# LSTM recurrence: where the carried cell state is produced and how it is handed to the next step

A Trainium2 kernel in raw Bass, reviewed for correctness before it was run.

## The reference

~~~python
import numpy as np
import jax
import jax.numpy as jnp
def _softmax(x, axis=-1):
    return jax.nn.softmax(x, axis=axis)
def _gelu(x):
    return jax.nn.gelu(x, approximate=True)
def _silu(x):
    return jax.nn.silu(x)
def _sigmoid(x):
    return jax.nn.sigmoid(x)
def _layernorm(x, axis=-1, eps=1e-05):
    m = jnp.mean(x, axis=axis, keepdims=True)
    v = jnp.var(x, axis=axis, keepdims=True)
    return (x - m) / jnp.sqrt(v + eps)
def _scatter_add(tgt, idx, src, axis=0):
    return tgt.at[idx].add(src)
def _segment_sum(src, seg, n):
    return jax.ops.segment_sum(src, seg, n)
kernel_name = 'mk_cond_resid_d1_seqx_r2_bba3f0'
def setup_inputs(seed: int=0):
    np.random.seed(seed)
    _w = jnp.asarray
    def _rec_inputs():
        import jax
        import jax.numpy as jnp
        _rk = jax.random.key(seed)
        x = -0.000125 + 0.9999 * jax.random.normal(jax.random.fold_in(_rk, 1), (16, 512, 512), jnp.float32)
        _lenS = 512 - jax.random.randint(jax.random.fold_in(_rk, 7), (16,), 0, max(1, 512 // 4) + 1, jnp.int32)
        _lenS2 = 512 - jax.random.randint(jax.random.fold_in(_rk, 8), (16,), 0, max(1, 512 // 4) + 1, jnp.int32)
        cond_1024 = -0.00493535 + 1.00056 * jax.random.normal(jax.random.fold_in(_rk, 11), (16, 512), jnp.float32)
        return (x, cond_1024)
    x, cond_1024 = _rec_inputs()
    def _L0_cond_setup():
        import jax, jax.numpy as jnp
        import numpy as np
        import math
        N, T, D, H = (64, 256, 512, 512)
        key = jax.random.key(seed)
        k1, k2, k3, k4 = jax.random.split(key, 4)
        x = jax.random.normal(k1, (N, T, D), dtype=jnp.float32)
        h0 = jax.random.normal(k2, (N, H), dtype=jnp.float32)
        Wx = jax.random.normal(k3, (D, 4 * H), dtype=jnp.float32) / math.sqrt(D)
        Wh = jax.random.normal(k4, (H, 4 * H), dtype=jnp.float32) / math.sqrt(H)
        b = jnp.zeros((4 * H,), dtype=jnp.float32)
        return {'x': x, 'h0': h0, 'Wx': Wx, 'Wh': Wh, 'b': b}
    _L0_cond_all = _L0_cond_setup()
    _L0_cond_in = {k: v for k, v in _L0_cond_all.items() if k in ('Wx', 'Wh', 'b')}
    del _L0_cond_all
    return {'x': x, 'cond_1024': cond_1024, 'L0_cond_Wx': _L0_cond_in['Wx'], 'L0_cond_Wh': _L0_cond_in['Wh'], 'L0_cond_b': _L0_cond_in['b']}
def reference(x, cond_1024, L0_cond_Wx, L0_cond_Wh, L0_cond_b):
    import jax
    import jax.numpy as jnp
    def _L0_cond_ref(x, h0, Wx, Wh, b):
        import jax, jax.numpy as jnp
        import numpy as np
        import math
        N, T, D, H = (64, 256, 512, 512)
        Hdim = h0.shape[1]
        xW = jnp.einsum('ntd,dg->ntg', x, Wx) + b
        def step(carry, xw_t):
            prev_h, prev_c = carry
            a = xw_t + prev_h @ Wh
            i = jax.nn.sigmoid(a[:, :Hdim])
            f = jax.nn.sigmoid(a[:, Hdim:2 * Hdim])
            o = jax.nn.sigmoid(a[:, 2 * Hdim:3 * Hdim])
            g = jnp.tanh(a[:, 3 * Hdim:])
            next_c = f * prev_c + i * g
            next_h = o * jnp.tanh(next_c)
            return ((next_h, next_c), next_h)
        c0 = jnp.zeros_like(h0)
        _, hs = jax.lax.scan(step, (h0, c0), jnp.swapaxes(xW, 0, 1))
        return jnp.swapaxes(hs, 0, 1)
    x = x + _L0_cond_ref(x, cond_1024, L0_cond_Wx, L0_cond_Wh, L0_cond_b)
    return x
_drawn_inputs = setup_inputs
def setup_inputs(seed=0):
    import zlib
    import numpy as np
    out = dict(_drawn_inputs(seed))
    spreads = {'L0_cond_b': (0.0, 0.1)}
    factors = {}
    for name, (base, spread) in spreads.items():
        noise = np.random.default_rng([zlib.crc32(name.encode()), seed]).standard_normal(out[name].shape)
        drawn = base * np.exp(spread * noise) if base else spread * noise
        out[name] = jnp.asarray(drawn.astype(out[name].dtype))
    for name, factor in factors.items():
        out[name] = (out[name] * factor).astype(out[name].dtype)
    return out
~~~

## The kernel before

This version passed the check below.

~~~python
from contextlib import ExitStack
import concourse.bass as bass
from concourse import mybir
ALU = mybir.AluOpType
ACT = mybir.ActivationFunctionType
AX = mybir.AxisListType
F32 = mybir.dt.float32
F16 = mybir.dt.float16
BF16 = mybir.dt.bfloat16
I32 = mybir.dt.int32
TINY = 2.0 ** -60
H_SCALE = 2.0 ** 13
G, Q, C, B = 4, 4, 4, 16
NG = 2
CHUNK = 16
QUARTER = 4
QUARTERS = CHUNK // QUARTER
PE_LOW = 3
LATE_PAIRS = {0: 4, 5: 5, 6: 6, 9: 7}
GATE_ORDER = (3, 1, 0, 2)
def lstm_kernel(nc, x, h0, wx, wh, bias, out):
    P, T = out.shape[0], out.shape[1]
    F = C * B
    CHUNKS = T // CHUNK
    HALF = CHUNK // 2
    GL = 256
    assert P == 128 and T % CHUNK == 0 and CHUNKS >= 2 and x.shape[1] == T // 2
    with ExitStack() as ctx:
        def sb(name, shape, dt):
            return ctx.enter_context(nc.sbuf_tensor(name, shape, dt))
        def psum(name, shape, dt):
            return ctx.enter_context(nc.psum_tensor(name, shape, dt))
        def sem(name):
            return ctx.enter_context(nc.semaphore(name))
        w32 = {k: sb(f"{k}32", [128, C, NG * Q, GL], F32) for k in ("wx", "wh")}
        w_high = {k: sb(f"{k}_high", [128, C, NG * Q, GL], F16) for k in ("wx", "wh")}
        w_low = {k: sb(f"{k}_low", [128, C, NG * Q, GL], F16) for k in ("wx", "wh")}
        b_rows = sb("b_rows", [128, NG, GL], F32)
        h0_feat = sb("h0_feat", [128, C, B], F32)
        ones = sb("ones", [128, 128], F32)
        ones_16 = sb("ones_16", [128, 128], BF16)
        diagonal = sb("diagonal", [128, 128], I32)
        minus_unit = sb("minus_unit", [128, 128], F16)
        wx_units = [sb(f"wx_unit{k}", [128, 128], F32) for k in range(2)]
        w_tops = sb("w_tops", [128, 2, C], F32)
        tops = sb("tops", [128, 3], F32)
        bounds = sb("bounds", [128, 3], F32)
        exponents = sb("exponents", [128, 3], I32)
        scale_bits = sb("scale_bits", [128, 3], I32)
        inverse_bits = sb("inverse_bits", [128, 3], I32)
        wx_scale, wh_scale, h0_scale = (scale_bits[:, n:n + 1].bitcast(F32) for n in range(3))
        wx_inverse, wh_inverse = (inverse_bits[:, n:n + 1].bitcast(F32) for n in range(2))
        half_scale = sb("half_scale", [128, 2], F32)
        top_scale = sb("top_scale", [128, 1], F32)
        one_gate = sb("one_gate", [128, 1], F32)
        h0_cap = sb("h0_cap", [128, 1], F32)
        factors = sb("factors", [128, 2], F32)
        h0_scaling = sb("h0_scaling", [128, 1], F32)
        step_inverse = sb("step_inverse", [128, 2], F32)
        mask_base = sb("mask_base", [128, 2], F32)
        x_tops = sb("x_tops", [128, QUARTERS + 1], F32)
        x_top = sb("x_top", [128, 1], BF16)
        x_bound = sb("x_bound", [128, 1], F32)
        x_exponent = sb("x_exponent", [128, 1], I32)
        x_scale_bits = sb("x_scale_bits", [128, 1], I32)
        acc_scale = sb("acc_scale", [128, 1], F32)
        acc_inverse = sb("acc_inverse", [128, 1], I32)
        first_inverse = sb("first_inverse", [128, 2], F32)
        scales = [sb(f"scales{i}", [128, 2], F32) for i in range(2)]
        masks = [sb(f"masks{i}", [128, 2], F32) for i in range(2)]
        x_ring = [sb(f"x_ring{i}", [128, CHUNK // 2, 2 * F], F32) for i in range(2)]
        x_halves = sb("x_halves", [128, CHUNK // 2, C, 2, 2 * B], F16)
        step_mask = sb("step_mask", [128, 2], F32)
        out_ring = [sb(f"out_ring{i}", [128, HALF, F], F32) for i in range(2)]
        h_halves = [sb(f"h_halves{i}", [128, C, 3, B], F16) for i in range(2)]
        h_feat = [sb(f"h_feat{i}", [128, C, B], F32) for i in range(2)]
        turned = [sb(f"turned{n}", [128, 8, 2, B], F32) for n in range(NG)]
        o_preact = [sb(f"o_preact{n}", [128, 2, B], F32) for n in range(NG)]
        gates = [[sb(f"gates{p}{n}", [128, 5, 2 * B], F32) for n in range(NG)] for p in range(2)]
        products = [sb(f"products{n}", [128, 2, 2 * B], F32) for n in range(NG)]
        acc = [psum(f"acc{p}", [128, NG, 512], F32) for p in range(2)]
        x_accs = psum("x_accs", [128, 2, NG, GL], F32)
        x_acc = [x_accs[:, i] for i in range(2)]
        mailbox = [psum(f"mailbox{n}", [128, 512], F32) for n in range(NG)]
        preact = [mailbox[n][:, 0:96].rearrange("p (k b) -> p k b", b=B) for n in range(NG)]
        cell = [mailbox[n][:, 128:128 + 2 * B] for n in range(NG)]
        wx_sums = mailbox[0][:, 256:260]
        x_sums = mailbox[1][:, 256:257]
        wh_sums = mailbox[0][:, 260:264]
        spare = mailbox[1][:, 0:512]
        rooms = [acc[p][:].rearrange("p b (q g) -> p b q g", g=GL) for p in range(2)]
        rooms.append(x_accs[:].rearrange("p b n g -> p b n g"))
        room_of = (0, 1, 2, 0, 1, 0)
        room_free = (0, 0, 0, 1, 2, 4)
        cell_tanh = [mailbox[n][:, 480:480 + 2 * B] for n in range(NG)]
        w_loaded = {k: [sem(f"{k}_loaded{c}") for c in range(C)] for k in ("wx", "wh")}
        b_loaded = sem("b_loaded")
        h0_loaded = sem("h0_loaded")
        x_loaded = [sem(f"x_loaded{i}") for i in range(2)]
        out_free = [sem(f"out_free{i}") for i in range(2)]
        ones_ready = sem("ones_ready")
        zeroed = sem("zeroed")
        dve_setup = sem("dve_setup")
        tops_ready = sem("tops_ready")
        sums_ready = sem("sums_ready")
        wx_scale_ready = sem("wx_scale_ready")
        wh_scale_ready = sem("wh_scale_ready")
        wx_high_done = sem("wx_high_done")
        wh_high_done = sem("wh_high_done")
        wx_low_done = sem("wx_low_done")
        wx_last_high = sem("wx_last_high")
        wx_last_low = sem("wx_last_low")
        diagonal_ready = sem("diagonal_ready")
        minus_ready = sem("minus_ready")
        units_ready = sem("units_ready")
        low_placed = sem("low_placed")
        wh_low_done = sem("wh_low_done")
        b_ready = sem("b_ready")
        x_tops_done = sem("x_tops_done")
        x_top_ready = sem("x_top_ready")
        x_sum_ready = sem("x_sum_ready")
        x_scale_ready = sem("x_scale_ready")
        scale_step = sem("scale_step")
        x_high_ready = sem("x_high_ready")
        x_ready = sem("x_ready")
        bias_placed = sem("bias_placed")
        x_summed = sem("x_summed")
        acc_filled = sem("acc_filled")
        mask_cleared = sem("mask_cleared")
        mask_ready = sem("mask_ready")
        acc_ready = sem("acc_ready")
        turned_ready = sem("turned_ready")
        preact_ready = sem("preact_ready")
        gates_ready = sem("gates_ready")
        o_preact_ready = [sem(f"o_preact_ready{n}") for n in range(NG)]
        products_ready = sem("products_ready")
        cell_ready = sem("cell_ready")
        cell_kept = sem("cell_kept")
        h_parts_ready = [sem(f"h_parts_ready{n}") for n in range(NG)]
        h_high_ready = sem("h_high_ready")
        h_feat_ready = sem("h_feat_ready")
        h_ready = sem("h_ready")
        out_ready = sem("out_ready")
        block = ctx.enter_context(nc.Block())
        @block.sync
        def _(sp):
            for c in range(C):
                sp.dma_start(w32["wx"][:, c, 0:Q], wx[:, c, 0:Q]).then_inc(w_loaded["wx"][c], 16)
            sp.dma_start(x_ring[0][:], x[:, 0:CHUNK // 2, :]).then_inc(x_loaded[0], 16)
            for c in range(C):
                sp.dma_start(w32["wh"][:, c, 0:Q], wh[:, c, 0:Q]).then_inc(w_loaded["wh"][c], 16)
            sp.dma_start(x_ring[1][:], x[:, CHUNK // 2:CHUNK, :]).then_inc(x_loaded[1], 16)
            for first in range(0, T, QUARTER):
                chunk, at = divmod(first, CHUNK)
                half, slot = divmod(at, HALF)
                sp.wait_ge(out_ready, first + QUARTER)
                sp.dma_start(out[:, first:first + QUARTER, :], out_ring[half][:, slot:slot + QUARTER]).then_inc(out_free[half], 16)
                if chunk + 2 < CHUNKS:
                    ahead = first // 2 + CHUNK
                    sp.dma_start(x_ring[chunk % 2][:, at // 2:at // 2 + QUARTER // 2], x[:, ahead:ahead + QUARTER // 2, :])\
                        .then_inc(x_loaded[chunk % 2], 16)
            for half in range(2):
                sp.wait_ge(out_free[half], 32 * CHUNKS + 1)
        @block.gpsimd
        def _(pool):
            pool.memset(ones[:], 1.0).then_inc(ones_ready, 1)
            pool.memset(ones_16[:], 1.0).then_inc(ones_ready, 1)
            pool.iota(diagonal[:], [[1, 128]], base=0, channel_multiplier=-1).then_inc(diagonal_ready, 1)
            for p in range(2):
                pool.memset(h_halves[p][:], 0.0).then_inc(zeroed, 1)
                for n in range(NG):
                    pool.memset(gates[p][n][:], 0.0).then_inc(zeroed, 1)
            for half in range(2):
                pool.memset(out_ring[half][:], 0.0).then_inc(out_free[half], 1)
            for parity in range(2):
                pool.memset(step_mask[:, parity:parity + 1], parity).then_inc(mask_cleared, 1)
            pool.wait_ge(mask_cleared, 2)
            for j in range(Q):
                for parity in range(2):
                    pool.memset(step_mask[32 * j:32 * j + B, parity:parity + 1], 1 - parity).then_inc(mask_ready, 1)
            pool.wait_ge(mask_ready, 2 * Q)
            for half in range(2):
                pool.wait_ge(out_free[half], 1)
            pool.wait_ge(units_ready, 2)
            for cols, scale in ((slice(0, 64), scale_bits[:, 0:1].bitcast(F32)), (slice(64, GL), half_scale[:, 0:1])):
                pool.tensor_scalar(w_high["wx"][:, C - 1, :, cols], w32["wx"][:, C - 1, :, cols], scale, None, ALU.mult)\
                    .then_inc(wx_last_high, 1)
            for t in range(T):
                pool.wait_ge(turned_ready, NG * t + 1)
                pool.tensor_tensor(o_preact[0][:], turned[0][:, 6:8, 0, :], turned[0][:, 6:8, 1, :], ALU.add)\
                    .then_inc(o_preact_ready[0], 1)
        @block.scalar
        def _(act):
            for c in range(C):
                act.dma_start(w32["wx"][:, c, Q:], wx[:, c, Q:]).then_inc(w_loaded["wx"][c], 16)
            act.dma_start(h0_feat[:], h0).then_inc(h0_loaded, 16)
            for c in range(C):
                act.dma_start(w32["wh"][:, c, Q:], wh[:, c, Q:]).then_inc(w_loaded["wh"][c], 16)
            act.dma_start(b_rows[:], bias).then_inc(b_loaded, 16)
            act.wait_ge(ones_ready, 2)
            act.activation(one_gate[:], ones[:, 0:1], ACT.Sigmoid)
            def high_of_w(k, n, c, done):
                act.activation(w_high[k][:, c, :, 0:64], w32[k][:, c, :, 0:64], ACT.Copy, scale=scale_bits[:, n:n + 1].bitcast(F32))
                act.activation(w_high[k][:, c, :, 64:GL], w32[k][:, c, :, 64:GL], ACT.Copy, scale=half_scale[:, n:n + 1])\
                    .then_inc(done, 1)
            def high_of_x(chunk, q):
                two = slice(QUARTER // 2 * q, QUARTER // 2 * (q + 1))
                act.activation(x_halves[:, two, :, 0, :], x_ring[chunk % 2][:, two, :].rearrange("p t (c b) -> p t c b", b=2 * B),
                               ACT.Copy, scale=scales[chunk % 2][:, 0:1]).then_inc(x_high_ready, 1)
            first_rescale = [act.alloc_register(f"first_rescale{k}") for k in range(2)]
            rescale = [act.alloc_register(f"rescale{k}") for k in range(2)]
            b_scale = [act.alloc_register(f"b_scale{p}") for p in range(2)]
            def place_bias(pair):
                act.activation(x_acc[pair % 2], b_rows[:], ACT.Copy, scale=b_scale[2 * pair // CHUNK % 2]).then_inc(bias_placed, 1)
            def fill(t):
                mask = masks[t // CHUNK % 2] if t > 0 else step_mask
                act.activation(acc[t % 2][:, :, 0:GL], x_acc[t // 2 % 2], ACT.Copy, scale=mask[:, t % 2:t % 2 + 1])\
                    .then_inc(acc_filled, 1)
            def take_low(k):
                c, n = divmod(k, NG)
                act.wait_ge(low_placed, k + 1)
                act.activation(w_low["wx"][:, c, n * Q:(n + 1) * Q].rearrange("p (b q) g -> p b q g", q=2), rooms[room_of[k]], ACT.Copy)\
                    .then_inc(wx_low_done, 1)
            act.wait_ge(wx_scale_ready, 1)
            high_of_w("wx", 0, 0, wx_high_done)
            high_of_w("wx", 0, 1, wx_high_done)
            take_low(0)
            high_of_w("wx", 0, 2, wx_high_done)
            take_low(1)
            take_low(2)
            take_low(3)
            act.wait_ge(b_loaded, 16)
            act.activation(b_rows[:, :, 64:GL], b_rows[:, :, 64:GL], ACT.Copy, scale=0.5).then_inc(b_ready, 1)
            act.wait_ge(wh_scale_ready, 1)
            high_of_w("wh", 1, 0, wh_high_done)
            take_low(4)
            act.wait_ge(x_loaded[0], 16)
            act.wait_ge(x_scale_ready, 1)
            high_of_x(0, 0)
            act.wait_ge(zeroed, 6)
            act.activation(h_halves[1][:, :, 1, :], h0_feat[:], ACT.Copy, scale=h0_scaling[:]).then_inc(h_high_ready, NG)
            for k in range(2):
                act.reg_load(first_rescale[k], first_inverse[0:1, k:k + 1].bitcast(I32))
                act.reg_load(rescale[k], step_inverse[0:1, k:k + 1].bitcast(I32))
            act.reg_load(b_scale[0], scales[0][0:1, 1:2].bitcast(I32))
            take_low(5)
            act.wait_ge(b_ready, 1)
            act.wait_ge(wx_low_done, 3)
            place_bias(0)
            high_of_w("wh", 1, 1, wh_high_done)
            high_of_w("wh", 1, 2, wh_high_done)
            act.wait_ge(mask_ready, 2 * Q)
            act.wait_ge(x_summed, 1)
            act.wait_ge(wx_low_done, 2 * PE_LOW)
            fill(0)
            high_of_w("wh", 1, 3, wh_high_done)
            place_bias(1)
            high_of_x(0, 1)
            for t in range(T):
                par = t % 2
                chunk, at = divmod(t, CHUNK)
                if t % 2 == 1 and t + 3 < T:
                    act.wait_ge(acc_filled, t + 1)
                    place_bias((t + 3) // 2)
                if t + 1 < T:
                    if t % 2 == 1:
                        act.wait_ge(x_summed, (t + 1) // 2 + 1)
                    fill(t + 1)
                def three_gates(n):
                    act.wait_ge(preact_ready, NG * t + n + 1)
                    act.activation(gates[par][n][:, 1:4, :], preact[n].rearrange("p (g c) b -> p g (c b)", c=2), ACT.Tanh,
                                   scale=(rescale if t > 0 else first_rescale)[0]).then_inc(gates_ready, 1)
                def last_gate(n):
                    act.wait_ge(o_preact_ready[n], t + 1)
                    act.activation(gates[par][n][:, 4, :], o_preact[n][:].rearrange("p c b -> p (c b)"), ACT.Sigmoid,
                                   scale=(rescale if t > 0 else first_rescale)[1]).then_inc(h_parts_ready[n], 1)
                def tanh_of_cell(n):
                    act.wait_ge(cell_ready, NG * t + n + 1)
                    act.activation(cell_tanh[n], cell[n], ACT.Tanh, scale=0.5)\
                        .then_inc(h_parts_ready[n], 1)
                three_gates(0)
                last_gate(0)
                three_gates(1)
                tanh_of_cell(0)
                last_gate(1)
                tanh_of_cell(1)
                if chunk == 0 and at in (0, 1):
                    high_of_x(chunk, at + 2)
                if at in (12, 13, 14, 15) and chunk + 1 < CHUNKS:
                    if at == 12:
                        act.wait_ge(x_scale_ready, chunk + 2)
                        act.reg_load(b_scale[(chunk + 1) % 2], scales[(chunk + 1) % 2][0:1, 1:2].bitcast(I32))
                        act.wait_ge(x_loaded[(chunk + 1) % 2], 16 + 16 * QUARTERS * ((chunk + 1) // 2))
                    high_of_x(chunk + 1, at - 12)
        @block.tensor
        def _(pe):
            def keep_busy(times):
                for _ in range(times):
                    pe.matmul(spare[:, 0:128], ones_16[:], ones_16[:], start=True, stop=True, skip_group_check=True)
            pe.wait_ge(ones_ready, 2)
            pe.wait_ge(w_loaded["wx"][2], 32)
            keep_busy(38)
            pe.wait_ge(tops_ready, 1)
            pe.matmul(wx_sums[:, 0:1], ones[:], tops[:, 0:1], start=True, stop=True).then_inc(sums_ready, 1)
            keep_busy(10)
            def place_low(k):
                c, n = divmod(k, NG)
                room = rooms[room_of[k]]
                if room_free[k] > 0:
                    pe.wait_ge(wx_low_done, room_free[k])
                for unit, cols in enumerate((slice(0, 64), slice(64, GL))):
                    for b in range(2):
                        q = n * Q + 2 * b
                        pe.matmul(room[:, b, :, cols], wx_units[unit][:], w32["wx"][:, c, q:q + 2, cols], start=unit == 0, stop=False,
                                  skip_group_check=True)
                pe.wait_ge(wx_high_done, c + 1)
                for b in range(2):
                    q = n * Q + 2 * b
                    last = pe.matmul(room[:, b], minus_unit[:], w_high["wx"][:, c, q:q + 2], start=False, stop=True, skip_group_check=True)
                last.then_inc(low_placed, 1)
            pe.wait_ge(minus_ready, 1)
            pe.wait_ge(units_ready, 2)
            for k in range(3):
                place_low(k)
            pe.wait_ge(x_top_ready, 1)
            pe.matmul(x_sums, ones_16[:], x_top[:], start=True, stop=True).then_inc(x_sum_ready, 1)
            place_low(3)
            pe.wait_ge(tops_ready, 2)
            pe.matmul(wh_sums[:, 1:3], ones[:], tops[:, 1:3], start=True, stop=True).then_inc(sums_ready, 1)
            for k in range(4, 2 * PE_LOW):
                place_low(k)
            def input_part(pair, of):
                for c in of:
                    for half, w in ((0, w_high["wx"]), (1, w_high["wx"]), (0, w_low["wx"])):
                        for j in range(Q):
                            last = pe.matmul(x_acc[pair % 2][32 * j:32 * j + 32], x_halves[:, pair % (CHUNK // 2), c, half],
                                             w[:, c].rearrange("p (n q) g -> p q n g", q=Q)[:, j],
                                             start=False, stop=False, skip_group_check=True)
                return last
            def recurrent_low(par, n, of):
                for c in of:
                    for j in range(Q):
                        pe.matmul(acc[par][32 * j:32 * j + 32, n, 0:GL], h_halves[1 - par][:, c, 0:2], w_low["wh"][:, c, n * Q + j],
                                  start=False, stop=False, skip_group_check=True)
            def recurrent_high(par, n, of):
                for c in of:
                    for j in range(Q):
                        last = pe.matmul(acc[par][32 * j:32 * j + 32, n, 0:GL], h_halves[1 - par][:, c, 1:3], w_high["wh"][:, c, n * Q + j],
                                         start=False, stop=c == C - 1, skip_group_check=True)
                return last
            pe.wait_ge(scale_step, 1)
            keep_busy(12)
            pe.wait_ge(zeroed, 6)
            pe.wait_ge(x_ready, 1)
            pe.wait_ge(bias_placed, 1)
            pe.wait_ge(wx_low_done, 4)
            input_part(0, (0, 1))
            pe.wait_ge(wx_last_low, 1)
            input_part(0, (3,))
            pe.wait_ge(wx_low_done, 2 * PE_LOW)
            input_part(0, (2,)).then_inc(x_summed, 1)
            pe.wait_ge(acc_filled, 1)
            pe.wait_ge(h_ready, 3)
            for c in range(C):
                if c == C - 1:
                    pe.wait_ge(bias_placed, 2)
                    input_part(1, (0, 1))
                pe.wait_ge(wh_low_done, c + 1)
                recurrent_low(0, 0, (c,))
                first = recurrent_high(0, 0, (c,))
                recurrent_low(0, 1, (c,))
                second = recurrent_high(0, 1, (c,))
                if c == C - 1:
                    first.then_inc(acc_ready, 1)
                    second.then_inc(acc_ready, 1)
            for t in range(T):
                par = t % 2
                chunk, at = divmod(t, CHUNK)
                if t > 0:
                    pe.wait_ge(h_high_ready, NG * t + 1)
                    recurrent_low(par, 0, (0, 1))
                    recurrent_low(par, 1, (0, 1))
                    pe.wait_ge(h_ready, 3 * t + 1)
                    recurrent_high(par, 0, (0, 1))
                    pe.wait_ge(h_high_ready, NG * t + 2)
                    recurrent_low(par, 0, (2, 3))
                    pe.wait_ge(h_ready, 3 * t + 2)
                    recurrent_high(par, 0, (2,))
                    pe.wait_ge(h_ready, 3 * t + 3)
                    recurrent_high(par, 0, (3,)).then_inc(acc_ready, 1)
                    recurrent_high(par, 1, (0, 1))
                    recurrent_low(par, 1, (2, 3))
                    recurrent_high(par, 1, (2, 3)).then_inc(acc_ready, 1)
                if at == 6 and chunk + 1 < CHUNKS:
                    pe.wait_ge(x_top_ready, chunk + 2)
                    pe.matmul(x_sums, ones_16[:], x_top[:], start=True, stop=True).then_inc(x_sum_ready, 1)
                if t + 1 < T:
                    pair = (t + 3) // 2
                    if 2 * pair >= T:
                        pe.wait_ge(acc_filled, t + 2)
                    elif t % 2 == 1:
                        if t == 1:
                            pe.wait_ge(x_ready, 2)
                        if at == 13:
                            pe.wait_ge(x_ready, QUARTERS + CHUNK // 2 * chunk + 1)
                        pe.wait_ge(bias_placed, pair + 1)
                        input_part(pair, (0,))
                        pe.wait_ge(acc_filled, t + 2)
                        input_part(pair, (1,))
                    else:
                        input_part(pair, (2,))
                        pe.wait_ge(acc_filled, t + 2)
                        input_part(pair, (3,)).then_inc(x_summed, 1)
        @block.vector
        def _(dve):
            count = [0]
            def then(ins):
                count[0] += 1
                ins.then_inc(dve_setup, 1)
                dve.wait_ge(dve_setup, count[0])
            def search_w(k, n, c):
                dve.wait_ge(w_loaded[k][c], 32)
                dve.tensor_reduce(w_tops[:, n, c:c + 1], w32[k][:, c], AX.XY, ALU.max, apply_absolute_value=True)\
                    .then_inc(dve_setup, 1)
                count[0] += 1
            def scale_of(sums, a, b):
                then(dve.tensor_scalar(bounds[:, a:b], sums[:, a:b], TINY, None, ALU.max))
                then(dve.tensor_scalar(exponents[:, a:b], bounds[:, a:b].bitcast(I32), 0x7F800000, None, ALU.bitwise_and))
                dve.tensor_scalar(scale_bits[:, a:b], exponents[:, a:b], -1.0, float((127 + 14 + 127) << 23), ALU.mult, ALU.add)
                then(dve.tensor_scalar(inverse_bits[:, a:b], exponents[:, a:b], float(-(14 << 23)), None, ALU.add))
            def low_of_w(k, n, c, done):
                dve.scalar_tensor_tensor(w_low[k][:, c, :, 0:64], w32[k][:, c, :, 0:64], scale_bits[:, n:n + 1].bitcast(F32),
                                         w_high[k][:, c, :, 0:64], ALU.mult, ALU.subtract)
                dve.scalar_tensor_tensor(w_low[k][:, c, :, 64:GL], w32[k][:, c, :, 64:GL], half_scale[:, n:n + 1],
                                         w_high[k][:, c, :, 64:GL], ALU.mult, ALU.subtract).then_inc(done, 1)
            dve.wait_ge(diagonal_ready, 1)
            dve.tensor_scalar(minus_unit[:], diagonal[:], 0.0, -1.0, ALU.is_equal, ALU.mult).then_inc(minus_ready, 1)
            for c in range(C):
                search_w("wx", 0, c)
            dve.wait_ge(dve_setup, count[0])
            dve.tensor_reduce(tops[:, 0:1], w_tops[:, 0], AX.X, ALU.max).then_inc(tops_ready, 1)
            dve.wait_ge(x_loaded[0], 16)
            dve.tensor_reduce(x_tops[:, 0:1], x_ring[0][:, 0:CHUNK // 4], AX.XY, ALU.max, apply_absolute_value=True)\
                .then_inc(x_tops_done, 1)
            dve.wait_ge(sums_ready, 1)
            scale_of(wx_sums, 0, 1)
            dve.tensor_scalar(half_scale[:, 0:1], wx_scale, 0.5, None, ALU.mult).then_inc(wx_scale_ready, 1)
            dve.tensor_scalar(wx_units[0][:], diagonal[:], 0.0, wx_scale, ALU.is_equal, ALU.mult).then_inc(units_ready, 1)
            dve.wait_ge(wx_scale_ready, 1)
            dve.tensor_scalar(wx_units[1][:], diagonal[:], 0.0, half_scale[:, 0:1], ALU.is_equal, ALU.mult).then_inc(units_ready, 1)
            dve.tensor_reduce(x_tops[:, 1:2], x_ring[0][:, CHUNK // 4:], AX.XY, ALU.max, apply_absolute_value=True)\
                .then_inc(x_tops_done, 1)
            dve.wait_ge(h0_loaded, 16)
            then(dve.tensor_reduce(tops[:, 2:3], h0_feat[:], AX.XY, ALU.max, apply_absolute_value=True))
            dve.wait_ge(x_tops_done, 2)
            dve.tensor_reduce(x_top[:], x_tops[:, 0:2], AX.X, ALU.max).then_inc(x_top_ready, 1)
            for c in range(C):
                search_w("wh", 1, c)
            dve.wait_ge(dve_setup, count[0])
            dve.tensor_reduce(tops[:, 1:2], w_tops[:, 1], AX.X, ALU.max).then_inc(tops_ready, 1)
            def x_bound_of():
                dve.tensor_scalar(x_bound[:], x_sums, TINY, None, ALU.max).then_inc(scale_step, 1)
            def x_exponent_of(top):
                dve.tensor_scalar(x_exponent[:], top.bitcast(I32), 0x7F800000, None, ALU.bitwise_and).then_inc(scale_step, 1)
            def x_scale_of():
                dve.tensor_scalar(x_scale_bits[:], x_exponent[:], -1.0, float((127 + 14 + 127) << 23), ALU.mult, ALU.add)\
                    .then_inc(scale_step, 1)
            def acc_scale_of():
                dve.tensor_scalar(acc_scale[:], x_scale_bits[:].bitcast(F32), wx_scale, top_scale[:], ALU.mult, ALU.min)\
                    .then_inc(scale_step, 1)
            def scales_of(par):
                dve.tensor_scalar(scales[par][:], factors[:], acc_scale[:], None, ALU.mult).then_inc(scale_step, 1)
            def acc_inverse_of():
                dve.tensor_scalar(acc_inverse[:], acc_scale[:].bitcast(I32), -1.0, float(254 << 23), ALU.mult, ALU.add)\
                    .then_inc(scale_step, 1)
            def masks_of(par):
                dve.tensor_scalar(masks[par][:], mask_base[:], acc_inverse[:].bitcast(F32), None, ALU.mult).then_inc(x_scale_ready, 1)
            dve.wait_ge(x_sum_ready, 1)
            x_bound_of()
            dve.wait_ge(scale_step, 1)
            x_exponent_of(x_bound[:])
            dve.memset(x_tops[:, QUARTERS:], TINY / 128).then_inc(x_tops_done, 1)
            dve.wait_ge(scale_step, 2)
            x_scale_of()
            dve.tensor_copy(factors[:, 0:1], wx_inverse)
            dve.memset(factors[:, 1:2], 1.0)
            dve.wait_ge(sums_ready, 2)
            scale_of(wh_sums, 1, 3)
            dve.tensor_scalar(half_scale[:, 1:2], wh_scale, 0.5, None, ALU.mult).then_inc(wh_scale_ready, 1)
            dve.tensor_scalar(top_scale[:], wh_scale, H_SCALE, None, ALU.mult)
            dve.tensor_scalar(h0_cap[:], wh_scale, h0_scale, None, ALU.mult)
            dve.tensor_scalar(step_inverse[:, 0:1], wh_inverse, 1 / H_SCALE, None, ALU.mult)
            dve.tensor_scalar(step_inverse[:, 1:2], wh_inverse, 2 / H_SCALE, None, ALU.mult)
            dve.wait_ge(mask_ready, 2 * Q)
            then(dve.tensor_scalar(mask_base[:], step_mask[:], wh_scale, H_SCALE, ALU.mult, ALU.mult))
            dve.wait_ge(scale_step, 3)
            acc_scale_of()
            dve.wait_ge(scale_step, 4)
            then(dve.tensor_scalar(acc_scale[:], acc_scale[:], h0_cap[:], None, ALU.min))
            scales_of(0)
            acc_inverse_of()
            then(dve.tensor_scalar(h0_scaling[:], acc_scale[:], wh_inverse, None, ALU.mult))
            dve.wait_ge(scale_step, 6)
            dve.tensor_copy(first_inverse[:, 0:1], acc_inverse[:].bitcast(F32))
            then(dve.tensor_scalar(first_inverse[:, 1:2], acc_inverse[:].bitcast(F32), 2.0, None, ALU.mult))
            masks_of(0)
            dve.wait_ge(wx_last_high, 2)
            low_of_w("wx", 0, C - 1, wx_last_low)
            dve.wait_ge(h_high_ready, NG)
            dve.scalar_tensor_tensor(h_halves[1][:, :, 2, :], h0_feat[:], h0_scaling[:], h_halves[1][:, :, 1, :],
                                     ALU.mult, ALU.subtract).then_inc(h_ready, 3)
            def low_of_x(chunk, q):
                two = slice(QUARTER // 2 * q, QUARTER // 2 * (q + 1))
                halves = x_halves[:, two].rearrange("p t c s b -> p (t c) s b")
                dve.wait_ge(x_high_ready, QUARTERS * chunk + q + 1)
                dve.scalar_tensor_tensor(halves[:, :, 1, :], x_ring[chunk % 2][:, two, :].rearrange("p t (c b) -> p (t c) b", b=2 * B),
                                         scales[chunk % 2][:, 0:1], halves[:, :, 0, :], ALU.mult, ALU.subtract).then_inc(x_ready, 1)
            def low_of_x_pair(chunk, pair):
                halves = x_halves[:, pair]
                dve.wait_ge(x_high_ready, QUARTERS * chunk + pair // 2 + 1)
                dve.scalar_tensor_tensor(halves[:, :, 1, :], x_ring[chunk % 2][:, pair, :].rearrange("p (c b) -> p c b", b=2 * B),
                                         scales[chunk % 2][:, 0:1], halves[:, :, 0, :], ALU.mult, ALU.subtract).then_inc(x_ready, 1)
            low_of_x(0, 0)
            for c in range(C):
                dve.wait_ge(wh_high_done, c + 1)
                low_of_w("wh", 1, c, wh_low_done)
            for t in range(T):
                par = t % 2
                chunk, at = divmod(t, CHUNK)
                later = (chunk + 1) % 2
                nth = [NG * t + n + 1 for n in range(NG)]
                def turn(n):
                    dve.wait_ge(acc_ready, nth[n])
                    dve.transpose(turned[n][:].rearrange("p g s b -> p (g s b)"), acc[par][:, n, 0:GL]).then_inc(turned_ready, 1)
                def add_three(n):
                    dve.wait_ge(turned_ready, nth[n])
                    dve.tensor_tensor(preact[n], turned[n][:, 0:6, 0, :], turned[n][:, 0:6, 1, :], ALU.add)\
                        .then_inc(preact_ready, 1)
                def add_last(n):
                    dve.tensor_tensor(o_preact[n][:], turned[n][:, 6:8, 0, :], turned[n][:, 6:8, 1, :], ALU.add)\
                        .then_inc(o_preact_ready[n], 1)
                def gate_products(n):
                    dve.wait_ge(gates_ready, nth[n])
                    dve.scalar_tensor_tensor(products[n][:], gates[par][n][:, 2:4, :], 1.0, gates[par][n][:, 0:2, :],
                                             ALU.add, ALU.mult).then_inc(products_ready, 1)
                def new_cell(n):
                    dve.wait_ge(products_ready, nth[n])
                    dve.scalar_tensor_tensor(cell[n], products[n][:, 0, :], 0.5, products[n][:, 1, :],
                                             ALU.mult, ALU.add).then_inc(cell_ready, 1)
                def keep_cell(n):
                    dve.scalar_tensor_tensor(gates[1 - par][n][:, 0, :], products[n][:, 0, :], 0.5, products[n][:, 1, :],
                                             ALU.mult, ALU.add).then_inc(cell_kept, 1)
                def high_of_h(n):
                    og, ct = (k.rearrange("p (c b) -> p c b", b=B) for k in (gates[par][n][:, 4, :], cell_tanh[n]))
                    dve.wait_ge(h_parts_ready[n], 2 * (t + 1))
                    dve.scalar_tensor_tensor(h_halves[par][:, 2 * n:2 * n + 2, 1, :], og, H_SCALE, ct, ALU.mult, ALU.mult)\
                        .then_inc(h_high_ready, 1)
                def full_h(n):
                    og, ct = (k.rearrange("p (c b) -> p c b", b=B) for k in (gates[par][n][:, 4, :], cell_tanh[n]))
                    dve.scalar_tensor_tensor(h_feat[par][:, 2 * n:2 * n + 2, :], og, H_SCALE, ct, ALU.mult, ALU.mult)\
                        .then_inc(h_feat_ready, 1)
                def low_of_h(first, blocks, kept):
                    cs = slice(first, first + blocks)
                    dve.wait_ge(h_feat_ready, NG * t + kept)
                    dve.tensor_tensor(h_halves[par][:, cs, 2, :], h_feat[par][:, cs, :], h_halves[par][:, cs, 1, :], ALU.subtract)\
                        .then_inc(h_ready, 1)
                turn(0)
                add_three(0)
                turn(1)
                gate_products(0)
                if at == 6 and chunk + 1 < CHUNKS:
                    dve.wait_ge(x_sum_ready, chunk + 2)
                add_three(1)
                new_cell(0)
                add_last(1)
                gate_products(1)
                high_of_h(0)
                new_cell(1)
                full_h(0)
                keep_cell(0)
                low_of_h(0, 2, 1)
                high_of_h(1)
                full_h(1)
                keep_cell(1)
                low_of_h(2, 1, 2)
                low_of_h(3, 1, 2)
                dve.wait_ge(cell_kept, NG * (t + 1))
                half, slot = divmod(at, HALF)
                if slot == 0:
                    dve.wait_ge(out_free[half], 32 * chunk + 1)
                x_now = x_ring[chunk % 2][:, at // 2, :].rearrange("p (c s b) -> p c s b", s=2, b=B)[:, :, at % 2, :]
                dve.scalar_tensor_tensor(out_ring[half][:, slot, :].rearrange("p (c b) -> p c b", b=B), h_feat[par][:],
                                         1 / H_SCALE, x_now, ALU.mult, ALU.add).then_inc(out_ready, 1)
                if chunk == 0 and at in (0, 1, 2):
                    low_of_x(chunk, at + 1)
                if chunk > 0 and at in LATE_PAIRS:
                    low_of_x_pair(chunk, LATE_PAIRS[at])
                if chunk + 1 == CHUNKS:
                    continue
                if at in (1, 2, 3, 4):
                    if at == 1:
                        dve.wait_ge(x_loaded[later], 16 + 16 * QUARTERS * ((chunk + 1) // 2))
                    q = at - 1
                    dve.tensor_reduce(x_tops[:, q:q + 1], x_ring[later][:, QUARTER // 2 * q:QUARTER // 2 * (q + 1), :], AX.XY, ALU.max,
                                      apply_absolute_value=True).then_inc(x_tops_done, 1)
                elif at == 5:
                    dve.wait_ge(x_tops_done, QUARTERS * (chunk + 1) + 3)
                    dve.tensor_reduce(x_top[:], x_tops[:], AX.X, ALU.max).then_inc(x_top_ready, 1)
                elif at == 6:
                    x_exponent_of(x_sums)
                elif at == 7:
                    dve.wait_ge(scale_step, 5 * chunk + 7)
                    x_scale_of()
                elif at == 8:
                    dve.wait_ge(scale_step, 5 * chunk + 8)
                    acc_scale_of()
                elif at == 10:
                    dve.wait_ge(scale_step, 5 * chunk + 9)
                    scales_of(later)
                    acc_inverse_of()
                elif at == 11:
                    dve.wait_ge(scale_step, 5 * chunk + 11)
                    masks_of(later)
                elif at in (12, 13, 14, 15):
                    low_of_x_pair(chunk + 1, at - 12)
def kernel(**inputs):
    import numpy as np
    from concourse import bacc
    from concourse.bass_utils import run_bass_kernel_spmd
    nc = bacc.Bacc("TRN2", target_bir_lowering=False, num_devices=1)
    x = np.asarray(inputs["x"])
    T = x.shape[1]
    def features_first(a):
        return a.reshape(B, -1, Q, C, 32).transpose(2, 4, 1, 3, 0).reshape(128, -1, C * B)
    def weight_tiles(w):
        w = w.reshape(Q, C, 32, G, Q, NG, 2, 32)[:, :, :, GATE_ORDER]
        return w.transpose(0, 2, 1, 5, 4, 3, 6, 7).reshape(128, C, NG * Q, 256)
    def bias_rows(b):
        rows = b.reshape(G, Q, NG, 2, 32)[list(GATE_ORDER)].transpose(1, 2, 0, 3, 4).reshape(Q, 1, NG, 256)
        return rows.repeat(2 * B, axis=1).reshape(128, NG, 256)
    laid = {
        "x": features_first(x).reshape(128, T // 2, 2, C, B).transpose(0, 1, 3, 2, 4).reshape(128, T // 2, 2 * C * B),
        "h0": features_first(np.asarray(inputs["cond_1024"])[:, None]).reshape(128, C, B),
        "wx": weight_tiles(np.asarray(inputs["L0_cond_Wx"])),
        "wh": weight_tiles(np.asarray(inputs["L0_cond_Wh"])),
        "b": bias_rows(np.asarray(inputs["L0_cond_b"])),
    }
    arrays, args = {}, []
    for name, a in laid.items():
        a = np.ascontiguousarray(a)
        arrays[f"in_{name}"] = a
        args.append(nc.dram_tensor(f"in_{name}", a.shape, mybir.dt.from_np(a.dtype), kind="ExternalInput").ap())
    args.append(nc.dram_tensor("out_0", (128, T, C * B), F32, kind="ExternalOutput").ap())
    lstm_kernel(nc, *args)
    r = run_bass_kernel_spmd(nc, [arrays], core_ids=[0])
    y = np.asarray(r.results[0]["out_0"])
    return np.ascontiguousarray(y.reshape(Q, 32, T, C, B).transpose(4, 2, 0, 3, 1).reshape(B, T, Q * C * 32))
~~~

## The change

Each step needs the new cell value twice: in PSUM for the tanh, and in slot 0 of the next step's gate buffer for the gate products. The vector engine used to compute it a second time into that slot, and it is a busy engine in this loop. The scalar engine now copies the value from `cell[n]` after both tanh instructions. One `cell_kept` semaphore per half tells `gate_products(n)` that its carried cell is in place, so the vector engine drops two instructions and one wait per step.

~~~diff
--- before.py
+++ after.py
@@ -134,9 +134,9 @@
         gates_ready = sem("gates_ready")
         o_preact_ready = [sem(f"o_preact_ready{n}") for n in range(NG)]
         products_ready = sem("products_ready")
         cell_ready = sem("cell_ready")
-        cell_kept = sem("cell_kept")
+        cell_kept = [sem(f"cell_kept{n}") for n in range(NG)]
         h_parts_ready = [sem(f"h_parts_ready{n}") for n in range(NG)]
         h_high_ready = sem("h_high_ready")
         h_feat_ready = sem("h_feat_ready")
         h_ready = sem("h_ready")
@@ -277,14 +277,18 @@
                 def tanh_of_cell(n):
                     act.wait_ge(cell_ready, NG * t + n + 1)
                     act.activation(cell_tanh[n], cell[n], ACT.Tanh, scale=0.5)\
                         .then_inc(h_parts_ready[n], 1)
+                def keep_cell(n):
+                    act.activation(gates[1 - par][n][:, 0, :], cell[n], ACT.Copy).then_inc(cell_kept[n], 1)
                 three_gates(0)
                 last_gate(0)
                 three_gates(1)
                 tanh_of_cell(0)
                 last_gate(1)
                 tanh_of_cell(1)
+                keep_cell(0)
+                keep_cell(1)
                 if chunk == 0 and at in (0, 1):
                     high_of_x(chunk, at + 2)
                 if at in (12, 13, 14, 15) and chunk + 1 < CHUNKS:
                     if at == 12:
@@ -540,17 +544,16 @@
                     dve.tensor_tensor(o_preact[n][:], turned[n][:, 6:8, 0, :], turned[n][:, 6:8, 1, :], ALU.add)\
                         .then_inc(o_preact_ready[n], 1)
                 def gate_products(n):
                     dve.wait_ge(gates_ready, nth[n])
+                    if t > 0:
+                        dve.wait_ge(cell_kept[n], t)
                     dve.scalar_tensor_tensor(products[n][:], gates[par][n][:, 2:4, :], 1.0, gates[par][n][:, 0:2, :],
                                              ALU.add, ALU.mult).then_inc(products_ready, 1)
                 def new_cell(n):
                     dve.wait_ge(products_ready, nth[n])
                     dve.scalar_tensor_tensor(cell[n], products[n][:, 0, :], 0.5, products[n][:, 1, :],
                                              ALU.mult, ALU.add).then_inc(cell_ready, 1)
-                def keep_cell(n):
-                    dve.scalar_tensor_tensor(gates[1 - par][n][:, 0, :], products[n][:, 0, :], 0.5, products[n][:, 1, :],
-                                             ALU.mult, ALU.add).then_inc(cell_kept, 1)
                 def high_of_h(n):
                     og, ct = (k.rearrange("p (c b) -> p c b", b=B) for k in (gates[par][n][:, 4, :], cell_tanh[n]))
                     dve.wait_ge(h_parts_ready[n], 2 * (t + 1))
                     dve.scalar_tensor_tensor(h_halves[par][:, 2 * n:2 * n + 2, 1, :], og, H_SCALE, ct, ALU.mult, ALU.mult)\
@@ -576,16 +579,13 @@
                 gate_products(1)
                 high_of_h(0)
                 new_cell(1)
                 full_h(0)
-                keep_cell(0)
                 low_of_h(0, 2, 1)
                 high_of_h(1)
                 full_h(1)
-                keep_cell(1)
                 low_of_h(2, 1, 2)
                 low_of_h(3, 1, 2)
-                dve.wait_ge(cell_kept, NG * (t + 1))
                 half, slot = divmod(at, HALF)
                 if slot == 0:
                     dve.wait_ge(out_free[half], 32 * chunk + 1)
                 x_now = x_ring[chunk % 2][:, at // 2, :].rearrange("p (c s b) -> p c s b", s=2, b=B)[:, :, at % 2, :]
~~~

## The check

The check is the build for the chip, then a run in the instruction-level simulator with its race detector on. The run must end, and the outputs must be finite and agree with the reference within bounds. The ways it can end:

A. it passes
B. a data race: two accesses to the same memory (SBUF, PSUM or DRAM) that nothing orders, a PSUM bank conflict among them
C. a semaphore race: a wait that different increments can meet, or an increment or clear that is not ordered with a wait and can change what the wait sees
D. deadlock or hang: instructions wait on each other for ever, whether the build finds the cycle, the simulator stops, or the run times out
E. NaN or inf turns up in an output or on the way
F. wrong values: finite, but they differ from the reference by more than the check allows
G. a read of memory that was never written or still holds another tile's data, or an access out of bounds
H. the build refuses the kernel: no space, an operand or instruction that the hardware rules do not allow, or a check of the builder such as low-precision accumulation
I. the chip stops the program with an error

## The review, before the run

**Carried value, SBUF side.**
- `keep_cell(n)` on ACT writes `gates[1 - par][n][:, 0, :]`. Its last reader is `gate_products(n)` of step t-1, which precedes `new_cell(n)` of step t on DVE. ACT has passed `cell_ready >= NG * t + n + 1`, so the overwrite is ordered.
- The next reader is `gate_products(n)` of step t+1, behind `dve.wait_ge(cell_kept[n], t)`. Steps 0..t-1 give exactly t increments per half, and step t's increment cannot come before that wait because it needs step t's `cell_ready`.
- At t = 0 the slot holds Pool's memset, ordered by `act.wait_ge(zeroed, 6)` and then `gates_ready`.
- The three gates and the last gate write slots 1 to 4, disjoint from slot 0.

**`cell[n]` bytes.** `new_cell(n)` of step t+1 follows `gate_products(n)`, which has waited for the copy. Safe.

**The removed wait** `dve.wait_ge(cell_kept, NG * (t + 1))`. The output instruction reads `h_feat`, already covered by the `h_feat_ready` wait in `low_of_h`. `products[n]` is rewritten by `gate_products(n)` of step t+1 behind its `gates_ready` wait, and ACT gives that increment only after its `cell_ready` wait on the reader, `new_cell(n)` of step t. Safe.

**Deadlock, values, build.** `keep_cell` waits for nothing beyond `tanh_of_cell(1)`, so no cycle forms. An fp32 Copy of an fp32 value carries the same cell the recompute gave. The shapes are [128, 32] on both sides. About 60 semaphores are in use, and PSUM is unchanged at 4 + 2 + 2 = 8 banks.

**PSUM banks: the doubtful place.** `mailbox[n]` is one 2 KiB bank holding `preact[n]` (0:96), `cell[n]` (128:160) and `cell_tanh[n]` (480:512). `mailbox[1]` also holds `x_sums` (column 256). The Trainium skill's "PSUM — Partial Sum Buffer" says two engines on one bank and quadrant collide even at different columns, reads against reads included, and that ordering must go by bank.

The old loop obeyed this everywhere. ACT's last touch of `mailbox[n]` in a step was `tanh_of_cell(n)`, and DVE waited for it through `h_parts_ready[n]`. The early `dve.wait_ge(x_sum_ready, chunk + 2)` before `add_three(1)`, and `pe.wait_ge(scale_step, 1)` before `keep_busy(12)`, separate accesses whose columns are disjoint. They look like bank ordering.

The new `keep_cell(n)` reads `mailbox[n]` after the increment that releases DVE:
- `tanh_of_cell(1)` increments `h_parts_ready[1]`. DVE then runs `high_of_h(1)` and `full_h(1)`, both reading `cell_tanh[1]`. ACT runs `keep_cell(0)` and then `keep_cell(1)`, the latter reading `cell[1]`. It is the same bank on all 128 partitions with no semaphore between them. By instruction lengths, `keep_cell(1)` falls about on `full_h(1)`.
- `full_h(0)` follows `new_cell(1)` on DVE, and `keep_cell(0)` follows `tanh_of_cell(1)` on ACT. These are also unordered in `mailbox[0]`.
- `add_three(0)` of step t+1 writes `preact[0]` before `gate_products(0)` waits on `cell_kept[0]`. Its chain is `acc_ready`, then PE, then `h_high_ready`/`h_ready` from DVE. PE's `acc_filled` and `bias_placed` waits point at ACT work before `keep_cell`. In most steps, t = 0 to 1 among them, this DVE write is unordered against ACT's read of the same bank.
- At `at == 6`, PE writes `x_sums` in `mailbox[1]` after `x_top_ready`, which does not imply that step 5's `keep_cell(1)` finished.

`add_three(1)` is covered: `gates_ready` from `three_gates(0)` of the new step comes after both copies on ACT.

The bytes are disjoint in each pair, so a detector working only on bytes would accept this version. One working by bank finds it in the first steps. A wait before `full_h`, or before `add_three(0)`, would each close only part of it.

**Least trust:** `act.activation(gates[1 - par][n][:, 0, :], cell[n], ACT.Copy)`, reading a bank already handed to DVE.

A 25%, B 66%, C 2%, D 2%, E 1%, F 1%, G 1%, H 1%, I 1%.

Forecast: B.

## The result

The version failed with a data race.

~~~text
PsumBankConflict: PSUM bank conflict (core 0): Activation READ(mailbox0) and the earlier DVE READ(mailbox0) both use PSUM bank 6, partitions 0-31, and nothing orders them: the earlier instruction is DVE instruction #69 and engine Activation is only synchronized with DVE instructions through #68. Two engines may not access one 2048-byte PSUM bank within the same 32-partition quadrant at the same time, reads included and whether or not their bytes overlap (here partitions 0-127 on DVE and 0-127 on Activation): the bank is one single-ported RAM per partition and the hardware does not arbitrate. On trn2 the NEFF runs to completion and NRT reports TRAINIUM_NC_ERROR_TYPE_PSUM_COLLISION (NRT_EXEC_COMPLETED_WITH_ERR, code 1004), a colliding read can return corrupted data and a colliding Activation or DVE write is mostly dropped; measured for every pairing of a PE write, an Activation read or write and a DVE read or write in one block, clean across quadrants and across banks. Order the two with a semaphore wait, or put them on different banks. (neuron-cc's scheduler fences such pairs, in a pass concourse does not run; Tile serializes the accesses to each PSUM bank.)
Prior Instruction I-58940 : DVE TensorScalarPtr out=[dt.float32@h_feat0_set:[[64, 128], [1, 32]]] in=[dt.float32@gates00_set+128:[[160, 128], [1, 32]], 8192, dt.float32@mailbox0_set+480:[[512, 128], [1, 32]]] op0=AluOpType.mult reverse0=False op1=AluOpType.mult reverse1=False apply_transpose=False is_tensor_scalar_addr=False is_scalar_tensor_tensor=True is_tensor_tensor_scan=False negate_second_output=False  update:S[h_feat_ready]++1
Current Instruction I-1570 : ACT Activation out=[dt.float32@gates10_set:[[160, 128], [1, 32]]] in=[dt.float32@mailbox0_set+128:[[512, 128], [1, 32]], 0, 1, 0] func=ActivationFunctionType.Copy  update:S[cell_kept0]++1
~~~

## The repair

A later version passed the same check. Against the failing version:

~~~diff
--- before.py
+++ after.py
@@ -279,6 +279,7 @@
                     act.activation(cell_tanh[n], cell[n], ACT.Tanh, scale=0.5)\
                         .then_inc(h_parts_ready[n], 1)
                 def keep_cell(n):
+                    act.wait_ge(h_feat_ready, NG * t + n + 1)
                     act.activation(gates[1 - par][n][:, 0, :], cell[n], ACT.Copy).then_inc(cell_kept[n], 1)
                 three_gates(0)
                 last_gate(0)
@@ -287,6 +288,8 @@
                 last_gate(1)
                 tanh_of_cell(1)
                 keep_cell(0)
+                if at == 6 and chunk + 1 < CHUNKS:
+                    act.wait_ge(scale_step, 5 * chunk + 7)
                 keep_cell(1)
                 if chunk == 0 and at in (0, 1):
                     high_of_x(chunk, at + 2)
@@ -397,6 +400,7 @@
                     recurrent_high(par, 1, (2, 3)).then_inc(acc_ready, 1)
                 if at == 6 and chunk + 1 < CHUNKS:
                     pe.wait_ge(x_top_ready, chunk + 2)
+                    pe.wait_ge(cell_kept[1], t)
                     pe.matmul(x_sums, ones_16[:], x_top[:], start=True, stop=True).then_inc(x_sum_ready, 1)
                 if t + 1 < T:
                     pair = (t + 3) // 2
@@ -538,6 +542,8 @@
                     dve.transpose(turned[n][:].rearrange("p g s b -> p (g s b)"), acc[par][:, n, 0:GL]).then_inc(turned_ready, 1)
                 def add_three(n):
                     dve.wait_ge(turned_ready, nth[n])
+                    if t > 0:
+                        dve.wait_ge(cell_kept[n], t)
                     dve.tensor_tensor(preact[n], turned[n][:, 0:6, 0, :], turned[n][:, 0:6, 1, :], ALU.add)\
                         .then_inc(preact_ready, 1)
                 def add_last(n):
@@ -545,8 +551,6 @@
                         .then_inc(o_preact_ready[n], 1)
                 def gate_products(n):
                     dve.wait_ge(gates_ready, nth[n])
-                    if t > 0:
-                        dve.wait_ge(cell_kept[n], t)
                     dve.scalar_tensor_tensor(products[n][:], gates[par][n][:, 2:4, :], 1.0, gates[par][n][:, 0:2, :],
                                              ALU.add, ALU.mult).then_inc(products_ready, 1)
                 def new_cell(n):
~~~

## Which parts matter

Each of these was run through the same check:

- the repair without its part at lines 548 to 549 (from `if t > 0:`) of the failing version: passed the check
- only the part of the repair at lines 282 to 282 (from `act.activation(gates[1 - par][n][:, 0, :], cell[n], ACT.Copy).then_inc`) of the failing version: failed with a data race ("PsumBankConflict: PSUM bank conflict (core 0): DVE WRITE(mailbox0) and the earlier Activation READ(mailbox0) both use PSUM bank 6, partitions 0-31, and nothing orders them: the earlier instruction is Activation instruction #46 and engine DVE is only synchronized with Activation instructions through #45. Two engines may not access one 2048-byte PSUM bank within the same 32-partition quadrant at the same time, reads included and whether or not their bytes overlap (here partitions 0-127 on Activation and 0-127 on DVE): the bank is one single-ported RAM per ")
- the repair without its part at lines 400 to 400 (from `pe.matmul(x_sums, ones_16[:], x_top[:], start=True, stop=True).then_in`) of the failing version: failed with a data race ("PsumBankConflict: PSUM bank conflict (core 0): PE WRITE(mailbox1) and the earlier Activation READ(mailbox1) both use PSUM bank 7, partitions 0-31, and nothing orders them: the earlier instruction is Activation instruction #97 and engine PE is only synchronized with Activation instructions through #95. Two engines may not access one 2048-byte PSUM bank within the same 32-partition quadrant at the same time, reads included and whether or not their bytes overlap (here partitions 0-127 on Activation and 0-127 on PE): the bank is one single-ported RAM per par")
- the repair without its part at lines 541 to 541 (from `dve.tensor_tensor(preact[n], turned[n][:, 0:6, 0, :], turned[n][:, 0:6`) of the failing version: failed with a data race ("PsumBankConflict: PSUM bank conflict (core 0): DVE WRITE(mailbox0) and the earlier Activation READ(mailbox0) both use PSUM bank 6, partitions 0-31, and nothing orders them: the earlier instruction is Activation instruction #46 and engine DVE is only synchronized with Activation instructions through #45. Two engines may not access one 2048-byte PSUM bank within the same 32-partition quadrant at the same time, reads included and whether or not their bytes overlap (here partitions 0-127 on Activation and 0-127 on DVE): the bank is one single-ported RAM per ")
- only the part of the repair at lines 290 to 290 (from `keep_cell(1)`) of the failing version: failed with a data race, as before
- only the part of the repair at lines 400 to 400 (from `pe.matmul(x_sums, ones_16[:], x_top[:], start=True, stop=True).then_in`) of the failing version: failed with a data race, as before

## Why

`mailbox[n]` is one 2 KiB PSUM bank. It holds `preact[n]` (columns 0:96), `cell[n]` (128:160) and `cell_tanh[n]` (480:512), so any two engines that use the bank must be ordered, whichever columns they touch.

Before the change, ACT's last use of the bank in a step was `tanh_of_cell(n)`. DVE waited for it through `h_parts_ready[n]`. The change adds a later ACT read, `act.activation(gates[1 - par][n][:, 0, :], cell[n], ACT.Copy)`. Its only signal, `cell_kept[n]`, is awaited in `gate_products(n)` of the next step. Meanwhile DVE still reads and writes the bank.

**The message.** The operands name the pair. DVE reads `mailbox0_set+480` and `gates00` into `h_feat0`, which is `full_h(0)` at an even step. ACT copies `mailbox0_set+128` into `gates10`, which is `keep_cell(0)`.

Counting DVE's instructions without the waits gives 58 before the loop. At t = 0, `turn(0)` is #59, `new_cell(1)` #68 and `full_h(0)` #69. `tanh_of_cell(1)` makes ACT wait for `cell_ready` of `new_cell(1)`, hence "through #68". `full_h(0)` comes next on DVE and `keep_cell(0)` next on ACT, with no semaphore between them. So the fault appears in the first step.

**The repair, part by part.**
- `act.wait_ge(h_feat_ready, NG * t + n + 1)` puts each copy behind DVE's `full_h(n)`, DVE's last use of that bank in the step apart from the `x_sums` read below. It removes the reported pair. Alone it fails one access later, on a DVE write against ACT #46. Counting ACT's ten DMA starts but not its waits and register loads, #46 is `keep_cell(0)` at t = 0, so the write is `add_three(0)` at t = 1.
- `dve.wait_ge(cell_kept[n], t)` in `add_three(n)` orders that write. The repair without it fails with the same message. The old wait in `gate_products` comes after this write, so it was too late.
- `pe.wait_ge(cell_kept[1], t)` orders PE's write of `x_sums`, a column of `mailbox[1]`, behind the previous step's copy. Without it the run fails on ACT #97. By the same count that is `keep_cell(1)` at t = 5, against the `at == 6` matmul. PE was ordered only through #95, `tanh_of_cell(1)`.
- `act.wait_ge(scale_step, 5 * chunk + 7)` keeps `keep_cell(1)` at `at == 6` behind `x_exponent_of(x_sums)`, a DVE read of the same bank. Setup leaves `scale_step` at 6 and this read makes it 7, so the value fits. By the code it is needed, since `h_feat_ready` comes before that read. The repair without it was not run.
- Dropping the wait from `gate_products` has no part in the cure: the repair that keeps it passes. The wait in `add_three(n)`, earlier on DVE, already covers it.

These waits rest on increments attached to the accesses concerned, so they order the accesses and do not merely silence the check. The only lone parts run were the `h_feat_ready` wait, the `scale_step` wait and the PE wait, and each failed.

**Not settled.** Whether the `add_three` wait is needed for n = 1 is not run. By the code it is redundant there, because DVE first waits in `gate_products(0)` for `three_gates(0)`, which follows both copies on ACT. No run shows output values of the failing version.

## On a chip

Yes, if the accesses meet in time: the Trainium skill's "PSUM — Partial Sum Buffer" reports ScalarE and VectorE reads of one bank and quadrant, disjoint columns included, raising `PSUM_COLLISION` (status 1004) and mostly returning wrong data, and the tool message says that a colliding read can return corrupted data. That could spoil the carried cell or `h_feat`. The tool message says a colliding DVE write is mostly dropped, but the same page says a write that collided only with a read landed intact, so the write of `preact` against this copy need not be lost. Nothing shown tells whether these short instructions would overlap on a real run.

## The review in hindsight

The forecast was right. The deciding step was to treat `mailbox[n]` as a bank, not as three column ranges, and to notice that the new copy reads it "after the increment that releases DVE". The review's second pair, "`full_h(0)` follows `new_cell(1)` on DVE, and `keep_cell(0)` follows `tanh_of_cell(1)` on ACT", is exactly the pair the tool reported.

Two further predictions were borne out by the partial runs: `add_three(0)` of the next step, and PE's `x_sums` write against step 5's `keep_cell(1)`. Its remark that a wait before `full_h`, or before `add_three(0)`, would each close only part also holds by the code, though neither was run alone.

One gap is real. It listed PE's write of `x_sums` at `at == 6` but not DVE's read of it, `x_exponent_of(x_sums)`, which shares `mailbox[1]` with `keep_cell(1)` of that step. The repair adds a wait for that pair. Searching every use of `x_sums` would have found it.

## What to carry to other kernels

When an instruction that touches PSUM moves to another engine, list every access to that 2 KiB bank by each engine, reads and small side columns included, and order each cross-engine pair that shares a 32-partition quadrant. A wait placed where the copied value is consumed protects the value but need not protect the bank: here the next step's write of `preact` came before it. One added wait may only uncover the next pair, so check accesses both before and after the moved instruction, and those made only on some trips, such as `at == 6`.
